# A change to a kernel

A Trainium2 kernel in raw Bass. Each change is traced through the code before it is run; then its result is given, and at the end why.

## The inputs

The reference program's inputs, by name, type and shape:

~~~text
L0_attn_x: float32 [16, 256, 128]
L0_attn_W_attn: float32 [128, 384]
L0_attn_b_attn: float32 [384]
L0_attn_W_proj: float32 [128, 128]
L0_attn_b_proj: float32 [128]
L0_attn_bias_table: float32 [32, 16]
L0_ffn_base_w: float32 [128, 128]
L0_ffn_base_b: float32 [128]
L0_ffn_lora_A: float32 [128, 8]
L0_ffn_lora_B: float32 [8, 8, 128]
L0_ffn_router_w: float32 [8, 128]
L0_ffn_router_b: float32 [8]
L1_attn_Wq: float32 [512, 128]
L1_attn_Wk: float32 [512, 128]
L1_attn_Wv: float32 [1024, 128]
L1_attn_Wg: float32 [1024, 128]
L1_attn_Wo: float32 [128, 1024]
L1_attn_gn_weight: float32 [1024]
L1_attn_gn_bias: float32 [1024]
L1_ffn_router_w: float32 [16, 128]
L1_ffn_bias: float32 [16]
L1_ffn_gate_w: float32 [16, 128, 128]
L1_ffn_up_w: float32 [16, 128, 128]
L1_ffn_down_w: float32 [16, 128, 128]
L1_ffn_sh_gate_w: float32 [128, 256]
L1_ffn_sh_up_w: float32 [128, 256]
L1_ffn_sh_down_w: float32 [256, 128]
~~~

## The kernel

This version passes the check below. Parts that the changes do not touch are left out, as marked.

~~~python
from contextlib import ExitStack
import concourse.bass as bass
from concourse import mybir
P = 128
F32 = mybir.dt.float32
F32R = mybir.dt.float32r
BF16 = mybir.dt.bfloat16
ALU = mybir.AluOpType
ACT = mybir.ActivationFunctionType
AX = mybir.AxisListType
BATCHES, T, C = 16, 256, 128
TILES = BATCHES * T // P
# ... lines 13 to 21 left out
    most = max(lead for lead, _ in stages)
    assert most <= units
    for step in range(-most, 0):
        for lead, emit in stages:
# ... lines 26 to 33 left out
        for lead, emit in stages:
# ... lines 35 to 49 left out
        first = taken[0]
# ... lines 51 to 59 left out
def ffn_lora_phase(nc, tag, banks, used, x_res, ident, neg_half, w, background, x_first=None, x_rest=None, split=None):
    U = 4
    with ExitStack() as ctx:
        def sb(name, shape, dt=F32):
            return ctx.enter_context(nc.sbuf_tensor(f"{tag}_{name}", shape, dt))
        bank = bank_taker(banks)
        def sem(name):
            return new_sem(nc, used, f"{tag}_{name}")
# ... lines 68 to 79 left out
        gate = sb("gate", [P, 2, GROUP, LORA_E], BF16)
# ... lines 81 to 85 left out
        ps_o = bank([LORA_ROWS + 1, 2, GT])
# ... lines 87 to 92 left out
        om_transposed, omT_ready, y_ready, x_updated = sem("om_transposed"), sem("omT_ready"), sem("y_ready"), sem("x_updated")
        block = ctx.enter_context(nc.Block())
        def count(it, u, back=0):
            return it * U + (u + 1 - back)
        def wait_free(engine, semaphore, value):
            if not isinstance(value, int) or value > 0:
                engine.wait_ge(semaphore, value)
# ... lines 100 to 123 left out
            def normalise(it, u):
                p = u % 2
                xg = x_group(it, u)
                dve.wait_ge(rstd_done, count(it, u))
                wait_free(dve, xn_transposed, count(it, u, 2))
                for j in range(GROUP):
                    last = dve.tensor_scalar(xn[:, p, j, :], xg[:, j, :], mv[:, p, j, 0:1], rstd[:, p, j:j + 1],
                                             ALU.subtract, ALU.mult)
                last.then_inc(xn_ready, 1)
# ... lines 133 to 255 left out
def moe_phase(nc, tag, banks, used, x_res, ident, neg_half, w, slots, y_rows, background, split=None, finish=None):
    with ExitStack() as ctx:
        def sb(name, shape, dt=F32):
            return ctx.enter_context(nc.sbuf_tensor(f"{tag}_{name}", shape, dt))
# ... lines 260 to 265 left out
        def sb(name, shape, dt=F32):
            return ctx.enter_context(nc.sbuf_tensor(f"{tag}_{name}", shape, dt))
        bank = bank_taker(banks)
        def sem(name):
            return new_sem(nc, used, f"{tag}_{name}")
# ... lines 271 to 276 left out
        rows = sb("rows", [P, TILES, ROW])
        x_hi = sb("x_hi", [P, GROUPS, GT], F32R)
        x_lo = sb("x_lo", [P, GROUPS, GT], F32R)
# ... lines 280 to 287 left out
        first = sb("first", [P, SG])
# ... lines 289 to 327 left out
        ps_a, ps_y = bank([P, 512]), bank([P, GT])
# ... lines 329 to 337 left out
        x_hi_ready, x_split, logits_ready, score_ready = sem("x_hi_ready"), sem("x_split"), sem("logits_ready"), sem("score_ready")
# ... lines 339 to 341 left out
        hu_ready, gated_ready, act_ready, act_transposed = sem("hu_ready"), sem("gated_ready"), sem("act_ready"), sem("act_transposed")
        actT_ready, down_done, shared_added = sem("actT_ready"), sem("down_done"), sem("shared_added")
        block = ctx.enter_context(nc.Block())
        def wait_free(engine, semaphore, value):
            if value > 0:
                engine.wait_ge(semaphore, value)
# ... lines 348 to 394 left out
                    lambda: dve.tensor_tensor(biased[:, :, :], score[:, :, :], w["bias"][:, :].unsqueeze(1).to_broadcast([P, SEG, MOE_E]), ALU.add),
# ... lines 396 to 569 left out
            def normalise(g):
                act.wait_ge(shift_done, g + 1)
                for j in range(g * GROUP, (g + 1) * GROUP):
                    last = act.activation(rows[:, j, 0:C], x_res[:, j, :], ACT.Identity, bias=shift[:, j:j + 1], scale=rstd[:, j:j + 1])
                last.then_inc(xn_ready, 1)
# ... lines 575 to 687 left out
        def sb(name, shape, dt=F32):
            return ctx.enter_context(nc.sbuf_tensor(f"{tag}_{name}", shape, dt))
        bank = bank_taker(banks)
        def sem(name):
            return new_sem(nc, used, f"{tag}_{name}")
        taken = sb("taken", [P, RB, ROW])
        x_hi = sb("block_x_hi", [P, 2, P], F32R)
        x_lo = sb("block_x_lo", [P, 2, P], F32R)
# ... lines 696 to 699 left out
        back = sb("back", [P, TILES, C])
        ps_h, ps_u, ps_a = bank([P, 2, 512]), bank([P, 2, 512]), bank([P, 2, 512])
        ps_x, ps_y = bank([P, 512])[:, 0:P], bank([P, 512])[:, 0:C]
# ... lines 703 to 705 left out
        x_transposed, x_hi_ready, x_split = sem("block_transposed"), sem("block_hi_ready"), sem("block_split")
        h_ready, u_ready, gated_ready, act_ready = sem("block_h_ready"), sem("block_u_ready"), sem("block_gated_ready"), sem("block_act_ready")
        act_transposed, actT_by_act, actT_by_dve = sem("block_act_transposed"), sem("actT_by_act"), sem("actT_by_dve")
        down_done, y_copied, x_updated = sem("block_down_done"), sem("y_copied"), sem("x_updated")
        block = ctx.enter_context(nc.Block())
        def wait_free(engine, semaphore, value):
            if value > 0:
                engine.wait_ge(semaphore, value)
# ... lines 714 to 850 left out
BATCH_TILES = T // P
HEAD_GROUPS = HEADS // 4
SLOTS = 4
WIDTH = 3 * P
NUM_BUCKETS, MAX_DISTANCE = 32, 128
MASKED = -1.0e30
def attention_phase(nc, tag, banks, used, x_res, ident, neg_half, w, background):
    GU = 2
    U = GU * HEADS
    Z, PR = 4, 8
    SCALE = HEAD_D ** -0.5
    with ExitStack() as ctx:
        def sb(name, shape, dt=F32):
            return ctx.enter_context(nc.sbuf_tensor(f"{tag}_{name}", shape, dt))
        bank = bank_taker(banks)
        def sem(name):
            return new_sem(nc, used, f"{tag}_{name}")
# ... lines 868 to 873 left out
        x_hi, x_lo = sb("x_hi", [P, GU, T], F32R), sb("x_lo", [P, GU, T], F32R)
# ... lines 875 to 885 left out
        ps_s, ps_p = bank([P, 2, 512]), bank([P, 2, 512])
        ps_qk, ps_av, ps_heads = bank([P, 2, T]), bank([P, 512])[:, 0:T], bank([P, 512])
        ps_heads = ps_heads[:, 0:T].rearrange("p (j i d) -> p j i d", j=BATCH_TILES, d=32)
        ps_f = bank([P, 512])
        ps_x = ps_v = ps_yT = ps_out = ps_f[:, 0:T]
        ones_set = sem("ones_set")
        stats_done, aggr_done, eps_added, rstd_done, xn_ready = (sem(n) for n in ("stats_done", "aggr_done", "eps_added", "rstd_done", "xn_ready"))
        xn_transposed, xnT_ready, v_projected, v_ready = (sem(n) for n in ("xn_transposed", "xnT_ready", "v_projected", "v_ready"))
        qk_projected, qk_copied, qk_hi_done, stack_ready = (sem(n) for n in ("qk_projected", "qk_copied", "qk_hi_done", "stack_ready"))
        scores_ready, biased_done, shifted0, shifted1 = (sem(n) for n in ("scores_ready", "biased_done", "shifted0", "shifted1"))
        z_transposed, prob_ready, av_done, avT_ready, inv_done, y_ready = (sem(n) for n in ("z_transposed", "prob_ready", "av_done", "avT_ready", "inv_done", "y_ready"))
        heads_transposed = sem("heads_transposed")
        x_hi_ready, x_split, x_biased = sem("x_hi_ready"), sem("x_split"), sem("x_biased")
        y_transposed, yT_ready, out_ready, x_updated = (sem(n) for n in ("y_transposed", "yT_ready", "out_ready", "x_updated"))
        block = ctx.enter_context(nc.Block())
        def unit(it, k, back=0):
            return it * U + (k + 1 - back)
        def seq(it, k, back=0):
            return it * GU + (k // HEADS + 1 - back)
        def wait_free(engine, semaphore, value):
            if not isinstance(value, int) or value > 0:
                engine.wait_ge(semaphore, value)
        def per_seq(at, emit):
            def stage(it, k):
                if k % HEADS == at:
                    emit(it, k)
            return stage
# ... lines 913 to 917 left out
            def stage(it, k):
                if k % 4 == 3:
                    emit(it, k)
            return stage
        def fours(it, k, back=0):
            return it * (U // 4) + (k // 4 + 1 - back)
        def hg_count(it, k, hg, back=0):
# ... lines 925 to 943 left out
            def normalise(it, k):
                p = k // HEADS % GU
                xs = x_seq(it, k)
                dve.wait_ge(rstd_done, seq(it, k))
                wait_free(dve, xn_transposed, seq(it, k, 1))
                for j in range(BATCH_TILES):
                    last = dve.tensor_scalar(xn[:, j, :], xs[:, j, :], mv[:, p, j, 0:1], rstd[:, p, j:j + 1],
                                             ALU.subtract, ALU.mult)
                last.then_inc(xn_ready, 1)
# ... lines 953 to 1061 left out
        def _(pe):
# ... lines 1063 to 1068 left out
            def project_v(it, k):
                p = k // HEADS % GU
                pe.wait_ge(xnT_ready, seq(it, k))
                for j in range(BATCH_TILES):
                    last = pe.matmul(ps_v[:, j * C:(j + 1) * C], xnT[:, p, j * P:(j + 1) * P], w["v_w"][:, :], start=True, stop=True)
                last.then_inc(v_projected, 1)
            def project_qk(it, k, hg):
                p = k // HEADS % GU
                if hg == 0:
                    pe.wait_ge(x_split, seq(it, k))
                wait_free(pe, qk_copied, hg_count(it, k, hg, 1))
                for i in range(2):
                    w_hi, w_lo = w["qk_hi"][:, i, hg, :], w["qk_lo"][:, i, hg, :]
                    pe.matmul(ps_qk[:, i, :], w_hi, x_hi[:, p, :], start=True, stop=False)
                    pe.matmul(ps_qk[:, i, :], w_hi, x_lo[:, p, :], start=False, stop=False)
                    last = pe.matmul(ps_qk[:, i, :], w_lo, x_hi[:, p, :], start=False, stop=True)
                last.then_inc(qk_projected, 1)
# ... lines 1086 to 1094 left out
            def transpose_z(it, k):
                pe.wait_ge(shifted0, unit(it, k))
                pe.wait_ge(shifted1, unit(it, k))
                wait_free(pe, prob_ready, unit(it, k, 2))
                for j in range(3):
                    last = pe.transpose(ps_p[:, k % 2, j * P:(j + 1) * P], z[:, k % Z, j * P:(j + 1) * P], ident[:, :])
                last.then_inc(z_transposed, 1)
            def attend(it, k):
# ... lines 1103 to 1110 left out
                for i in range(4):
                    pr, rows = prob[:, (k - 3 + i) % PR, :], slice(32 * i, 32 * i + 32)
                    last = pe.matmul(ps_av[rows, P:T], v_aug[:, p, 1, 4 * hg + i, :], pr[:, T:], start=False, stop=True, skip_group_check=True)
                last.then_inc(av_done, 1)
            def transpose_heads(it, k):
                pe.wait_ge(avT_ready, fours(it, k))
                wait_free(pe, y_ready, fours(it, k, 1))
                for j in range(BATCH_TILES):
                    last = pe.transpose(ps_heads[:, j].rearrange("p i d -> p (i d)"), avT[:, k // 4 % 2, j * P:(j + 1) * P], ident[:, :])
                last.then_inc(heads_transposed, 1)
            def transpose_y(it, k):
                pe.wait_ge(y_ready, fours(it, k))
                ahead = seq(it, k, -2)
                pe.wait_ge(v_ready, min(ahead, BATCHES) if isinstance(ahead, int) else ahead)
# ... lines 1125 to 1127 left out
            def project_out(it, k):
                pe.wait_ge(yT_ready, seq(it, k))
                for j in range(BATCH_TILES):
                    last = pe.matmul(ps_out[:, j * C:(j + 1) * C], yT[:, j * P:(j + 1) * P], w["proj_w"][:, :], start=True, stop=True)
                last.then_inc(out_ready, 1)
# ... lines 1133 to 1148 left out
def attention_weights(nc, ctx):
    def sb(name, shape, dt=F32):
        return ctx.enter_context(nc.sbuf_tensor(name, shape, dt))
# ... lines 1152 to 1166 left out
def flip_bias(nc, banks, used, w, weights_loaded, spread):
# ... lines 1168 to 1171 left out
    rows, out = flat(w["reversed_rows"]), flat(w["rel_bias"])
    with nc.Block() as block:
        @block.scalar
        def _(act):
            act.wait_ge(weights_loaded, len(ATTENTION_LOADS) * 16)
            act.mul(w["q_bias"], w["q_bias"], HEAD_D ** -0.5)
            act.copy(flat(w["qk_hi"]), flat(w["qk_w"])).then_inc(hi_done, 1)
            for n in range(0, chunks, 2):
                act.wait_ge(flipped, n + 1)
                act.copy(out[:, n * 512:(n + 1) * 512], ps[:, n, :]).then_inc(done, 1)
# ... lines 1182 to 1190 left out
        @block.tensor
        def _(pe):
            pe.wait_ge(weights_loaded, len(ATTENTION_LOADS) * 16)
            pe.wait_ge(spread, 16)
            for n in range(chunks):
# ... lines 1196 to 1207 stand in the diff
        bank = bank_taker(banks)
        def sem(name):
            return new_sem(nc, used, f"{tag}_{name}")
        stats = sb("stats", [P, 2, BATCH_TILES, 6])
        mv = sb("mv", [P, 2, BATCH_TILES, 2])
        var_eps = sb("var_eps", [P, 2, BATCH_TILES])
# ... lines 1214 to 1296 stand in the diff
                last.then_inc(stats_done, 1)
                dve.wait_ge(stats_done, seq(it, k))
                dve.nop(nofuse=True)
# ... lines 1300 to 1307 stand in the diff
                for j in range(BATCH_TILES):
                    last = dve.tensor_scalar(xn[:, j, :], xs[:, j, :], mv[:, p, j, 0:1], rstd[:, p, j:j + 1],
# ... lines 1310 to 1495 stand in the diff
    inv_freq = f(1.0) / f(10000.0) ** (np.arange(0, RET_D, 2, dtype=f) / f(RET_D))
    freqs = np.arange(T, dtype=f)[:, None] * inv_freq[None]
    emb = np.concatenate([freqs, freqs], axis=1).T
    sign = np.where(np.arange(RET_D) < RET_D // 2, f(-1), f(1))[:, None]
    cos_sin = np.concatenate([np.tile(np.cos(emb), (2, 1)), np.tile(np.sin(emb) * sign, (2, 1))], axis=1)
# ... lines 1501 to 1503 left out
    full = np.where(rel[None] >= 0, np.exp2(np.maximum(rel, 0)[None] * log_gamma[:, None, None]), f(0)) * f(RET_D ** -0.5)
    decay = np.concatenate([full[:, :P, :], full[:, P:, P:]], axis=2)
    return cos_sin.astype(f), decay.transpose(1, 0, 2).reshape(P, RET_H * WIDTH).astype(f)
def retention_weights(nc, ctx):
    def sb(name, shape, dt=F32):
# ... lines 1509 to 1515 stand in the diff
    width = stage.shape[1] // parts
    def on_scalar(act, i):
        at = slice(i * width, (i + 1) * width)
        act.wait_ge(loaded[i], 16)
        act.copy(hi[:, at], stage[:, at]).then_inc(hi_done, 1)
    def on_pool(pool, i):
        at = slice(i * width, (i + 1) * width)
# ... lines 1523 to 1525 left out
def in_last_iteration(engine, iterations, parts, emit):
    def stage(it, k):
        if isinstance(it, int) and it == iterations - 1 and k < parts:
            emit(engine, k)
    return stage
MOE_COLUMNS = 2 * (MOE_E + MOE_SHARED) * MOE_F
MOE_ROUTED = MOE_E * MOE_F
MOE_PARTS, RET_PARTS = 4, 16
def build(nc, d, out):
    with ExitStack() as ctx:
        def sb(name, shape, dt=F32):
            return ctx.enter_context(nc.sbuf_tensor(name, shape, dt))
        def sem(name):
            return ctx.enter_context(nc.semaphore(name))
        banks = ctx.enter_context(nc.psum_tensor("banks", [P, 8, 512], F32))
        x_res = sb("x_res", [P, TILES, C])
        ident = sb("ident", [P, P])
        neg_half = sb("neg_half", [P, 8])
# ... lines 1544 to 1550 left out
        before = sb("before", [P, MOE_G * MOE_G])
# ... lines 1552 to 1565 left out
        gate, up, shared_up = ((moe_hi[:, lo:hi], moe_lo[:, lo:hi]) for lo, hi in
# ... lines 1567 to 1572 left out
        with ExitStack() as attn_ctx:
            attn = attention_weights(nc, attn_ctx)
            with nc.Block() as block:
                @block.sync
                def _(sync):
                    first = FIRST_GROUPS * GROUP
                    sync.dma_start(x_res[:, 0:first, :], x_rows[:, 0:first, :]).then_inc(x_first, 16)
# ... lines 1580 to 1583 left out
                def _(act):
                    act.dma_start(attn["table"][:, :], d["bias_table"]).then_inc(table_loaded, 16)
                    act.dma_start(attn["hot"][:, :], d["bias_hot"]).then_inc(table_loaded, 16)
                    act.dma_start(ident[:, :], d["ident"]).then_inc(first_loaded, 16)
# ... lines 1588 to 1590 left out
                    first = FIRST_GROUPS * GROUP
                    act.dma_start(x_res[:, first:, :], x_rows[:, first:, :]).then_inc(x_rest, 16)
                    act.wait_ge(distances_ready, 1)
                    act.copy(attn["by_distance"][:, :], banks[0:HEADS, 0, :]).then_inc(distances_copied, 1)
# ... lines 1595 to 1619 left out
        with ExitStack() as stage_ctx:
            stage = stage_ctx.enter_context(nc.sbuf_tensor("moe_stage", [P, MOE_COLUMNS], F32))
# ... lines 1622 to 1624 left out
            def load_moe(sync, x_updated):
                for dst, name in moe_loads:
                    sync.dma_start(dst, d[name]).then_inc(moe_loaded, 16)
                for i in range(MOE_PARTS):
                    at = slice(i * MOE_COLUMNS // MOE_PARTS, (i + 1) * MOE_COLUMNS // MOE_PARTS)
                    sync.dma_start(stage[:, at], d["moe_w"][:, at]).then_inc(moe_part_loaded[i], 16)
            split_hi, split_lo = weight_split(nc, used, "moe", stage, moe_hi, moe_lo, moe_part_loaded, MOE_PARTS)
            def split_on_scalar(act, i):
                if i == 0:
                    act.wait_ge(moe_loaded, len(moe_loads) * 16)
                    act.copy(router_hi[:, :], router[:, :]).then_inc(router_split, 1)
# ... lines 1636 to 1644 left out
        with ExitStack() as ret_ctx:
            ret = retention_weights(nc, ret_ctx)
            with ExitStack() as stage_ctx:
                stage = stage_ctx.enter_context(nc.sbuf_tensor("ret_stage", [P, RET_COLUMNS], F32))
                def load_retention(sync):
                    for i in range(RET_PARTS):
                        at = slice(i * RET_COLUMNS // RET_PARTS, (i + 1) * RET_COLUMNS // RET_PARTS)
                        sync.dma_start(stage[:, at], d["ret_w"][:, at]).then_inc(ret_part_loaded[i], 16)
# ... lines 1653 to 1660 left out
        def store_x(sync, x_updated):
            for g in range(GROUPS):
                sync.wait_ge(x_updated, g + 1)
                rows = slice(g * GROUP, (g + 1) * GROUP)
                sync.dma_start(out_rows[:, rows, :], x_res[:, rows, :]).then_inc(out_stored, 16)
            sync.wait_ge(out_stored, GROUPS * 16)
        moe_phase(nc, "moe2", banks, used, x_res, ident, neg_half, moe | filled(1), d["slots"][1], d["y_rows"], lambda sync: None, finish=store_x)
def kernel(**inputs):
# ... lines 1669 to 1671 left out
    def arr(name):
        return np.asarray(inputs[name])
    host = {
# ... lines 1675 to 1686 left out
    host["moe_bias"] = np.tile(arr("L1_ffn_bias")[None], (P, 1))
    host["moe_before"] = np.tile(np.tril(np.ones((MOE_G, MOE_G), np.float32), -1).reshape(1, -1), (P, 1))
# ... lines 1689 to 1694 left out
    host["v_w"] = wa[:, 2 * C:]
    host["qk_bias"] = np.concatenate([stacked(ba[None, i * C:(i + 1) * C]).reshape(HEAD_GROUPS, P).T for i in range(2)], axis=1)
    slot = np.arange(P) // HEAD_D % SLOTS
    host["lo_slots"] = np.stack([slot // 2, slot % 2], axis=1).astype(np.float32)
    host["v_bias"] = np.tile(ba[None, 2 * C:], (P, 1))
    host["proj_w"], host["proj_bias"] = arr("L0_attn_W_proj"), np.tile(arr("L0_attn_b_proj")[None], (P, 1))
    host["bias_table"] = np.concatenate([arr("L0_attn_bias_table"), np.ones((1, HEADS), np.float32)])
    host["bias_hot"] = bucket_one_hot()
# ... lines 1703 to 1709 stand in the diff
    dram = {k: nc.dram_tensor(f"in_{k}", list(v.shape), F32, kind="ExternalInput").ap() for k, v in host.items()}
    out = nc.dram_tensor("out", [TILES * P, C], F32, kind="ExternalOutput").ap()
    dram["scratch"] = nc.dram_tensor("scratch", [HEADS, 2 * T], F32).ap()
    dram["slots"] = [nc.dram_tensor(f"slots{i}", [SLOT_ROWS, ROW], F32).ap() for i in range(2)]
    dram["y_rows"] = nc.dram_tensor("y_rows", [TOKENS + P, C], F32).ap()
    build(nc, dram, out)
    r = run_bass_kernel_spmd(nc, [{f"in_{k}": v for k, v in host.items()}], core_ids=[0])
    return r.results[0]["out"].reshape(BATCHES, T, C)
~~~

## The check

Each version is built for the chip and then run in the instruction-level simulator with its race detector on. The run must end, and the outputs must be finite and agree with the reference within bounds. A version can fail by a data race, a semaphore race, a deadlock, NaN or inf, wrong values, a read of memory that it has not written, or a refusal by the build. The simulator fills memory that was never written with NaN and refuses most reads of bytes that still belong to an earlier tile. The race detector takes semaphore waits and drains, with what follows from them, as order. Queue order serves between TensorE's matmuls and transposes, except in the row-tile case below; on another engine it does not order a compute instruction's write after an earlier compute instruction's read, whatever the distance. It also counts as data races, when nothing orders them, two engines on one PSUM bank and 32-partition quadrant, reads included; two matmuls from different row tiles of one tiling mode into one bank and quadrant; and two Pool instructions in which different Q7 cores both read or both write the same 16 partitions, the cores being counted from each operand's start partition. A wait on an engine's compute instruction covers its earlier compute instructions. Most reads of SBUF or PSUM bytes last written under another tensor's name are refused, padding included.

## Change 1, to the kernel above

~~~diff
--- before.py
+++ after.py
@@ -1196,12 +1196,11 @@
                 pe.matmul(ps[:, n, :], w["flip"][:, :], rows[:, n * 512:(n + 1) * 512], start=True, stop=True).then_inc(flipped, 1)
 RET_H, RET_D, RET_V = 8, 64, 128
 RET_COLUMNS = 2 * RET_H * RET_D + 2 * RET_H * RET_V
-VG_JOBS = 8
+RET_PAIRS = RET_H // 2
 def retention_phase(nc, tag, banks, used, x_res, ident, neg_half, w):
-    GU = 4
-    U = GU * RET_H
-    RING = 4
-    TWINS, PAIRS = 4, 2
+    GU = 2
+    U = GU * RET_PAIRS
+    GATES = 4
     with ExitStack() as ctx:
         def sb(name, shape, dt=F32):
             return ctx.enter_context(nc.sbuf_tensor(f"{tag}_{name}", shape, dt))
@@ -1214,83 +1213,69 @@
         rstd = sb("rstd", [P, 2, BATCH_TILES])
         xn = sb("xn", [P, BATCH_TILES, C])
         x_hi, x_lo = sb("x_hi", [P, 2, T], F32R), sb("x_lo", [P, 2, T], F32R)
-        twins = sb("twins", [P, TWINS, 2, 2, T])
-        turned = sb("turned", [P, 2, 2, T])
-        rotated = sb("rotated", [P, PAIRS, 2, T])
+        twins = sb("twins", [P, 2, 2, 2, T])
+        turned = sb("turned", [P, 2, 2, 2, T])
+        rotated = sb("rotated", [P, 2, 2, T])
         value = sb("value", [P, 2, BATCH_TILES, RET_H, RET_V])
-        gate = sb("gate", [P, 2, BATCH_TILES, RET_H, RET_V])
-        decayed = sb("decayed", [P, 2, WIDTH])
-        head_stats = sb("head_stats", [P, RING, BATCH_TILES, 6])
-        head_mv = sb("head_mv", [P, RING, BATCH_TILES, 2])
-        head_var = sb("head_var", [P, RING, BATCH_TILES])
-        head_rstd = sb("head_rstd", [P, RING, BATCH_TILES])
-        normed = sb("normed", [P, 2, BATCH_TILES, RET_V])
-        head_shift = sb("head_shift", [P, RING, BATCH_TILES])
-        weighted = sb("weighted", [P, RING, BATCH_TILES, RET_V])
-        affine = sb("affine", [P, 2, BATCH_TILES, RET_V])
-        zT = sb("zT", [P, BATCH_TILES, RET_H, P])
-        ps_r, ps_s, ps_o = bank([P, 2, 512]), bank([P, 2, 512]), bank([P, 2, 512])
-        ps_g = bank([P, 512])
-        ps_f = bank([P, 512])
-        ps_x = ps_out = ps_f[:, 0:T]
+        gate = sb("gate", [P, GATES, 2, T])
+        decayed = sb("decayed", [P, 2, 2, WIDTH])
+        head_stats = sb("head_stats", [P, 2, 4, 6])
+        head_mv = sb("head_mv", [P, 2, 4, 2])
+        head_var = sb("head_var", [P, 2, 4])
+        head_rstd = sb("head_rstd", [P, 2, 4])
+        head_shift = sb("head_shift", [P, 2, 4])
+        normed = sb("normed", [P, 2, 4, RET_V])
+        affine = sb("affine", [P, 2, 2, T])
+        z = sb("z", [P, 2, 2, T])
+        ps_a, ps_b, ps_s = bank([P, 512]), bank([P, 512]), bank([P, 2, 512])
+        ps_o, ps_z = bank([P, 2, 512]), bank([P, 512])
+        ps_out = bank([P, 512])[:, 0:T]
+        ps_x = ps_b[:, 0:T]
         stats_done, aggr_done, eps_added, rstd_done, xn_ready = (sem(n) for n in ("stats_done", "aggr_done", "eps_added", "rstd_done", "xn_ready"))
         xn_transposed, x_hi_ready, x_split = sem("xn_transposed"), sem("x_hi_ready"), sem("x_split")
-        plain_ready, swapped_even, swapped_odd = sem("plain_ready"), sem("swapped_even"), sem("swapped_odd")
-        swapped = (swapped_even, swapped_odd)
-        rot_projected, turned_ready, rotated_ready = sem("rot_projected"), sem("turned_ready"), sem("rotated_ready")
-        vg_projected, vg_ready = sem("vg_projected"), sem("vg_ready")
+        qk_projected, plain_ready, turned_ready, rotated_ready = (sem(n) for n in ("qk_projected", "plain_ready", "turned_ready", "rotated_ready"))
+        swapped = [sem("swapped0"), sem("swapped1")]
+        v_projected, value_ready, gate_projected, gate_ready = (sem(n) for n in ("v_projected", "value_ready", "gate_projected", "gate_ready"))
         scores_ready, decayed_ready, heads_ready = sem("scores_ready"), sem("decayed_ready"), sem("heads_ready")
         head_stats_done, head_aggr_done, head_eps_added, head_rstd_done = (sem(n) for n in ("head_stats_done", "head_aggr_done", "head_eps_added", "head_rstd_done"))
-        head_shift_done = sem("head_shift_done")
-        normed_ready, weighted_done, affine_ready, gated_ready = (sem(n) for n in ("normed_ready", "weighted_done", "affine_ready", "gated_ready"))
-        z_transposed, zT_ready, out_ready, x_updated = (sem(n) for n in ("z_transposed", "zT_ready", "out_ready", "x_updated"))
+        head_shift_done, normed_ready, normed_transposed, affine_ready = (sem(n) for n in ("head_shift_done", "normed_ready", "normed_transposed", "affine_ready"))
+        z_ready, out_added, x_updated = sem("z_ready"), sem("out_added"), sem("x_updated")
         block = ctx.enter_context(nc.Block())
-        def unit(it, k, back=0):
+        def pair(it, k, back=0):
             return it * U + (k + 1 - back)
         def seq(it, k, back=0):
-            return it * GU + (k // RET_H + 1 - back)
+            return it * GU + (k // RET_PAIRS + 1 - back)
         def wait_free(engine, semaphore, value):
             if not isinstance(value, int) or value > 0:
                 engine.wait_ge(semaphore, value)
+        def wait_ahead(engine, semaphore, value, most):
+            engine.wait_ge(semaphore, min(value, most) if isinstance(value, int) else value)
         def per_seq(at, emit):
             def stage(it, k):
-                if k % RET_H == at:
+                if k % RET_PAIRS == at:
                     emit(it, k)
             return stage
-        def pieces(tile, emit):
-            def stage(it, k):
-                if k % 4 == 3:
-                    emit(it, k, tile)
-            return stage
-        def piece(it, k, tile, back=0):
-            return (it * (U // 4) + k // 4) * BATCH_TILES + (tile + 1 - back)
         def x_seq(it, k):
-            return x_res[:, bass.ds((it * GU + k // RET_H) * BATCH_TILES, BATCH_TILES), :]
+            return x_res[:, bass.ds((it * GU + k // RET_PAIRS) * BATCH_TILES, BATCH_TILES), :]
         def swaps(it, k, back=0):
-            return (it * (U // 4) + k // 4 + 1 - back) * 4 * 16
+            return (it * (U // 2) + k // 2 + 1 - back) * 4 * 16
+        PAIRS_IN_ALL = BATCHES * RET_PAIRS
         @block.sync
         def _(sync):
             def swap_halves(it, k):
-                r, half = k // 2 % TWINS, RET_D // 2
-                sync.wait_ge(plain_ready, unit(it, k))
-                wait_free(sync, swapped[k // 2 % 2], swaps(it, k, 1))
+                r, half = k % 2, RET_D // 2
+                sync.wait_ge(plain_ready, pair(it, k))
+                wait_free(sync, swapped[r], swaps(it, k, 1))
                 for to, at in ((0, half), (half, 0)):
                     for head in range(2):
                         src = slice(head * RET_D + at, head * RET_D + at + half)
                         dst = slice(head * RET_D + to, head * RET_D + to + half)
-                        sync.dma_start(twins[dst, r, 1], twins[src, r, 0]).then_inc(swapped[k // 2 % 2], 16)
-            def per_pair(emit):
-                def stage(it, k):
-                    if k % 2 == 1:
-                        emit(it, k)
-                return stage
-            software_pipeline(sync, BATCHES // GU, U, [
-                (16, per_pair(swap_halves))])
+                        sync.dma_start(twins[dst, r, 1], twins[src, r, 0]).then_inc(swapped[r], 16)
+            software_pipeline(sync, BATCHES // GU, U, [(5, swap_halves)])
         @block.vector
         def _(dve):
-            dve.nop(nofuse=True).then_inc(x_updated, 1)
             def layernorm(it, k):
-                p = k // RET_H % 2
+                p = k // RET_PAIRS % 2
                 xs = x_seq(it, k)
                 for j in range(BATCH_TILES):
                     last = dve.bn_stats(stats[:, p, j, :], xs[:, j, :])
@@ -1300,8 +1285,8 @@
                 for j in range(BATCH_TILES):
                     last = dve.bn_aggr(mv[:, p, j, :], stats[:, p, j, :])
                 last.then_inc(aggr_done, 1)
-            def normalise(it, k):
-                p = k // RET_H % 2
+            def normalise_x(it, k):
+                p = k // RET_PAIRS % 2
                 xs = x_seq(it, k)
                 dve.wait_ge(rstd_done, seq(it, k))
                 wait_free(dve, xn_transposed, seq(it, k, 1))
@@ -1310,186 +1295,189 @@
                                              ALU.subtract, ALU.mult)
                 last.then_inc(xn_ready, 1)
             def split_x(it, k):
-                p = k // RET_H % 2
+                p = k // RET_PAIRS % 2
                 dve.wait_ge(x_hi_ready, seq(it, k))
                 dve.tensor_tensor(x_lo[:, p, :], ps_x, x_hi[:, p, :].bitcast(F32), ALU.subtract).then_inc(x_split, 1)
             def turn(it, k):
-                dve.wait_ge(swapped[k // 2 % 2], swaps(it, k))
-                wait_free(dve, rotated_ready, unit(it, k, 2))
-                dve.tensor_tensor(turned[:, k % 2], twins[:, k // 2 % TWINS, :, k % 2, :], w["cos_sin"][:, :, :], ALU.mult).then_inc(turned_ready, 1)
+                shape = [P, 2, 2, T]
+                dve.wait_ge(swapped[k % 2], swaps(it, k))
+                wait_free(dve, rotated_ready, pair(it, k, 2))
+                dve.tensor_tensor(turned[:, k % 2], twins[:, k % 2], w["cos_sin"][:, :, :].unsqueeze(2).to_broadcast(shape), ALU.mult).then_inc(turned_ready, 1)
             def decay(it, k):
-                dve.wait_ge(scores_ready, unit(it, k))
-                wait_free(dve, heads_ready, unit(it, k, 2))
-                dve.tensor_tensor(decayed[:, k % 2, :], ps_s[:, k % 2, 0:WIDTH], w["decay"][:, k % RET_H, :],
-                                  ALU.mult).then_inc(decayed_ready, 1)
+                h = k % RET_PAIRS * 2
+                dve.wait_ge(scores_ready, pair(it, k))
+                wait_free(dve, heads_ready, pair(it, k, 2))
+                dve.tensor_tensor(decayed[:, k % 2], ps_s[:, :, 0:WIDTH], w["decay"][:, h:h + 2, :], ALU.mult).then_inc(decayed_ready, 1)
             def head_statistics(it, k):
-                r = k % RING
-                dve.wait_ge(heads_ready, unit(it, k))
-                for j in range(BATCH_TILES):
-                    last = dve.bn_stats(head_stats[:, r, j, :], ps_o[:, k % 2, j * RET_V:(j + 1) * RET_V])
+                r = k % 2
+                dve.wait_ge(heads_ready, pair(it, k))
+                for i in range(4):
+                    last = dve.bn_stats(head_stats[:, r, i, :], ps_o[:, r, i * RET_V:(i + 1) * RET_V])
                 last.then_inc(head_stats_done, 1)
-                dve.wait_ge(head_stats_done, unit(it, k))
+                dve.wait_ge(head_stats_done, pair(it, k))
                 dve.nop(nofuse=True)
-                for j in range(BATCH_TILES):
-                    last = dve.bn_aggr(head_mv[:, r, j, :], head_stats[:, r, j, :])
+                for i in range(4):
+                    last = dve.bn_aggr(head_mv[:, r, i, :], head_stats[:, r, i, :])
                 last.then_inc(head_aggr_done, 1)
             def shift_of_head(it, k):
-                r = k % RING
-                dve.wait_ge(head_rstd_done, unit(it, k))
+                r = k % 2
+                dve.wait_ge(head_rstd_done, pair(it, k))
                 dve.scalar_tensor_tensor(head_shift[:, r, :], head_mv[:, r, :, 0], -1.0, head_rstd[:, r, :], ALU.mult, ALU.mult).then_inc(head_shift_done, 1)
-            def gate_head(it, k):
-                p, h = k // RET_H % 2, k % RET_H
-                dve.wait_ge(weighted_done, unit(it, k))
-                dve.tensor_tensor(affine[:, k % 2], weighted[:, k % RING], w["gn_bias"][:, h, :].unsqueeze(1).to_broadcast([P, BATCH_TILES, RET_V]),
-                                  ALU.add).then_inc(affine_ready, 1)
-                dve.wait_ge(affine_ready, unit(it, k))
-                if h % 4 == 0:
-                    dve.wait_ge(vg_ready, (it * GU + k // RET_H) * VG_JOBS + 6 + 2 * (h // 4))
-                dve.tensor_tensor(gate[:, p, :, h, :], affine[:, k % 2], gate[:, p, :, h, :], ALU.mult).then_inc(gated_ready, 1)
+            def gate_heads(it, k):
+                dve.wait_ge(affine_ready, pair(it, k))
+                dve.wait_ge(gate_ready, pair(it, k))
+                wait_free(dve, out_added, pair(it, k, 2))
+                dve.tensor_tensor(z[:, k % 2], affine[:, k % 2], gate[:, k % GATES], ALU.mult).then_inc(z_ready, 1)
             def residual(it, k):
-                dve.wait_ge(out_ready, seq(it, k, -1))
+                dve.wait_ge(out_added, pair(it, k))
                 xs = x_seq(it, k).rearrange("p j c -> p (j c)")
                 dve.tensor_tensor(xs, ps_out, xs, ALU.add).then_inc(x_updated, 1)
             software_pipeline(dve, BATCHES // GU, U, [
-                (12, turn), (19, per_seq(0, normalise)), (10, decay), (18, per_seq(0, split_x)),
-                (25, per_seq(0, layernorm)), (0, per_seq(RET_H - 1, residual)), (8, shift_of_head), (9, head_statistics),
-                (6, gate_head)])
+                (1, shift_of_head), (3, decay), (6, per_seq(0, split_x)), (4, turn), (2, head_statistics), (1, gate_heads),
+                (0, per_seq(RET_PAIRS - 1, residual)), (7, per_seq(0, normalise_x)), (8, per_seq(0, layernorm))])
         @block.gpsimd
         def _(pool):
             def inverse_std(it, k):
-                p = k // RET_H % 2
+                p = k // RET_PAIRS % 2
                 pool.wait_ge(aggr_done, seq(it, k))
                 pool.nop(nofuse=True)
                 pool.tensor_scalar(var_eps[:, p, :], mv[:, p, :, 1], LN_EPS, None, ALU.add).then_inc(eps_added, 1)
                 pool.wait_ge(eps_added, seq(it, k))
                 pool.tensor_tensor(rstd[:, p, :], var_eps[:, p, :], neg_half[:, 0:BATCH_TILES], ALU.pow).then_inc(rstd_done, 1)
             def rotate(it, k):
-                pool.wait_ge(turned_ready, unit(it, k))
-                wait_free(pool, scores_ready, unit(it, k // 2 * 2 + 1, 2 * PAIRS))
-                pool.tensor_tensor(rotated[:, k // 2 % PAIRS, k % 2, :], turned[:, k % 2, 0, :], turned[:, k % 2, 1, :],
-                                   ALU.add).then_inc(rotated_ready, 1)
+                pool.wait_ge(turned_ready, pair(it, k))
+                wait_free(pool, scores_ready, pair(it, k, 2))
+                pool.tensor_tensor(rotated[:, k % 2], turned[:, k % 2, 0], turned[:, k % 2, 1], ALU.add).then_inc(rotated_ready, 1)
             def inverse_head_std(it, k):
-                r = k % RING
-                pool.wait_ge(head_aggr_done, unit(it, k))
+                r = k % 2
+                pool.wait_ge(head_aggr_done, pair(it, k))
                 pool.nop(nofuse=True)
                 pool.tensor_scalar(head_var[:, r, :], head_mv[:, r, :, 1], LN_EPS, None, ALU.add).then_inc(head_eps_added, 1)
-                pool.wait_ge(head_eps_added, unit(it, k))
-                pool.tensor_tensor(head_rstd[:, r, :], head_var[:, r, :], neg_half[:, 0:BATCH_TILES], ALU.pow).then_inc(head_rstd_done, 1)
-            def weigh_head(it, k):
-                h = k % RET_H
-                pool.wait_ge(normed_ready, unit(it, k))
-                wait_free(pool, gated_ready, unit(it, k, RING))
-                pool.tensor_tensor(weighted[:, k % RING], normed[:, k % 2], w["gn_weight"][:, h, :].unsqueeze(1).to_broadcast([P, BATCH_TILES, RET_V]),
-                                   ALU.mult).then_inc(weighted_done, 1)
+                pool.wait_ge(head_eps_added, pair(it, k))
+                pool.tensor_tensor(head_rstd[:, r, :], head_var[:, r, :], neg_half[:, 0:4], ALU.pow).then_inc(head_rstd_done, 1)
             software_pipeline(pool, BATCHES // GU, U, [
-                (9, inverse_head_std), (25, per_seq(0, inverse_std)), (13, rotate), (8, weigh_head)])
+                (4, rotate), (2, inverse_head_std), (8, per_seq(0, inverse_std))])
         @block.scalar
         def _(act):
             def copy_x_hi(it, k):
                 act.wait_ge(xn_transposed, seq(it, k))
-                wait_free(act, vg_projected, (it * GU + k // RET_H - 1) * VG_JOBS)
-                act.copy(x_hi[:, k // RET_H % 2, :], ps_x).then_inc(x_hi_ready, 1)
+                wait_free(act, gate_projected, (it * GU + k // RET_PAIRS - 1) * RET_PAIRS)
+                act.copy(x_hi[:, k // RET_PAIRS % 2, :], ps_x).then_inc(x_hi_ready, 1)
             def copy_plain(it, k):
-                act.wait_ge(rot_projected, unit(it, k))
-                wait_free(act, turned_ready, unit(it, k // 2 * 2 + 1, 2 * TWINS))
-                act.copy(twins[:, k // 2 % TWINS, 0, k % 2, :], ps_r[:, k % 2, 0:T]).then_inc(plain_ready, 1)
-            def copy_vg(it, k):
-                p, n = k // RET_H % 2, k % RET_H
-                tile, half = n % 2, n // 2 % 2
-                act.wait_ge(vg_projected, unit(it, k))
-                if n < 4:
-                    wait_free(act, heads_ready, (it * GU + k // RET_H - 1) * RET_H)
-                    dst, func = value, ACT.Copy
-                else:
-                    wait_free(act, z_transposed, (it * GU + k // RET_H - 1) * 2 * BATCH_TILES + 1)
-                    dst, func = gate, ACT.Silu
-                act.activation(dst[:, p, tile, 4 * half:4 * half + 4, :].rearrange("p h v -> p (h v)"), ps_g[:, :], func).then_inc(vg_ready, 1)
-            def normalise_head(it, k):
-                r = k % RING
-                act.wait_ge(head_shift_done, unit(it, k))
-                wait_free(act, weighted_done, unit(it, k, 2))
-                for j in range(BATCH_TILES):
-                    last = act.activation(normed[:, k % 2, j, :], ps_o[:, k % 2, j * RET_V:(j + 1) * RET_V], ACT.Identity,
-                                          bias=head_shift[:, r, j:j + 1], scale=head_rstd[:, r, j:j + 1])
+                act.wait_ge(qk_projected, pair(it, k))
+                wait_free(act, turned_ready, pair(it, k, 2))
+                act.copy(twins[:, k % 2, 0].rearrange("p i t -> p (i t)"), ps_a[:, :]).then_inc(plain_ready, 1)
+            def copy_value(it, k):
+                p, n = k // RET_PAIRS % 2, k % RET_PAIRS
+                tile, half = n % 2, n // 2
+                act.wait_ge(v_projected, pair(it, k))
+                wait_free(act, heads_ready, (it * GU + k // RET_PAIRS - 1) * RET_PAIRS)
+                act.copy(value[:, p, tile, 4 * half:4 * half + 4, :].rearrange("p h v -> p (h v)"), ps_b[:, :]).then_inc(value_ready, 1)
+            def silu_gate(it, k):
+                act.wait_ge(gate_projected, pair(it, k))
+                wait_free(act, z_ready, pair(it, k, GATES))
+                act.activation(gate[:, k % GATES].rearrange("p i t -> p (i t)"), ps_a[:, :], ACT.Silu).then_inc(gate_ready, 1)
+            def normalise_heads(it, k):
+                r = k % 2
+                act.wait_ge(head_shift_done, pair(it, k))
+                wait_free(act, normed_transposed, pair(it, k, 2))
+                for i in range(4):
+                    last = act.activation(normed[:, r, i, :], ps_o[:, r, i * RET_V:(i + 1) * RET_V], ACT.Identity,
+                                          bias=head_shift[:, r, i:i + 1], scale=head_rstd[:, r, i:i + 1])
                 last.then_inc(normed_ready, 1)
-            def copy_zT(it, k, tile):
-                act.wait_ge(z_transposed, piece(it, k, tile, -1))
-                half = k // 4 % 2
-                if half == 0 and tile == 0:
-                    act.wait_ge(out_ready, seq(it, k))
-                act.copy(zT[:, tile, 4 * half:4 * half + 4, :].rearrange("p h t -> p (h t)"), ps_f[:, :]).then_inc(zT_ready, 1)
+            def scale_heads(it, k):
+                h = k % RET_PAIRS * 2
+                act.wait_ge(normed_transposed, pair(it, k))
+                wait_free(act, z_ready, pair(it, k, 2))
+                for i in range(2):
+                    last = act.activation(affine[:, k % 2, i, :], ps_z[:, i * T:(i + 1) * T], ACT.Identity,
+                                          bias=w["gn_bias"][:, h + i:h + i + 1], scale=w["gn_weight"][:, h + i:h + i + 1])
+                last.then_inc(affine_ready, 1)
             software_pipeline(act, BATCHES // GU, U, [
-                (18, per_seq(0, copy_x_hi)), (16, copy_plain), (8, normalise_head), (12, copy_vg),
-                (4, pieces(0, copy_zT)), (3, pieces(1, copy_zT))])
+                (1, normalise_heads), (6, per_seq(0, copy_x_hi)), (5, copy_plain), (5, copy_value), (1, scale_heads), (3, silu_gate)])
         @block.tensor
         def _(pe):
-            pe.nop(nofuse=True).then_inc(z_transposed, 1)
-            pe.nop(nofuse=True).then_inc(out_ready, 1)
+            def three_pass(out, lhs, rhs):
+                (l_hi, l_lo), (r_hi, r_lo) = lhs, rhs
+                pe.matmul(out, l_hi, r_hi, start=True, stop=False)
+                pe.matmul(out, l_hi, r_lo, start=False, stop=False)
+                return pe.matmul(out, l_lo, r_hi, start=False, stop=True)
+            def weights(column, width):
+                return [part[:, column:column + width] for part in w["projections"]]
             def transpose_x(it, k):
                 pe.wait_ge(xn_ready, seq(it, k))
-                wait_free(pe, zT_ready, (it * GU + k // RET_H - 2) * 4)
+                wait_free(pe, value_ready, pair(it, k, 2))
                 for j in range(BATCH_TILES):
                     last = pe.transpose(ps_x[:, j * P:(j + 1) * P], xn[:, j, :], ident[:, :])
                 last.then_inc(xn_transposed, 1)
-            def project_rotary(it, k):
-                p, n = k // RET_H % 2, k % RET_H
+            def project_qk(it, k):
+                p, n = k // RET_PAIRS % 2, k % RET_PAIRS
                 if n == 0:
                     pe.wait_ge(x_split, seq(it, k))
-                wait_free(pe, plain_ready, unit(it, k, 2))
-                column = (n % 2) * RET_H * RET_D + n // 2 * P
-                w_hi, w_lo = (part[:, column:column + P] for part in w["projections"])
-                out = ps_r[:, k % 2, 0:T]
-                pe.matmul(out, w_hi, x_hi[:, p, :], start=True, stop=False)
-                pe.matmul(out, w_hi, x_lo[:, p, :], start=False, stop=False)
-                pe.matmul(out, w_lo, x_hi[:, p, :], start=False, stop=True).then_inc(rot_projected, 1)
-            def project_vg(it, k):
-                p, n = k // RET_H % 2, k % RET_H
-                tile, half = n % 2, n // 2 % 2
-                column = 2 * RET_H * RET_D + (n // 4) * RET_H * RET_V + half * 512
-                w_hi, w_lo = (part[:, column:column + 512] for part in w["projections"])
-                hi, lo = (part[:, p, tile * P:(tile + 1) * P] for part in (x_hi, x_lo))
-                wait_free(pe, vg_ready, unit(it, k, 1))
-                pe.matmul(ps_g[:, :], hi, w_hi, start=True, stop=False)
-                pe.matmul(ps_g[:, :], hi, w_lo, start=False, stop=False)
-                pe.matmul(ps_g[:, :], lo, w_hi, start=False, stop=True).then_inc(vg_projected, 1)
+                if isinstance(it, int) and it * U + k < 3:
+                    wait_free(pe, plain_ready, pair(it, k, 1))
+                wait_free(pe, gate_ready, pair(it, k, 3))
+                for i in range(2):
+                    last = three_pass(ps_a[:, i * T:(i + 1) * T], weights(i * RET_H * RET_D + n * P, P), (x_hi[:, p, :], x_lo[:, p, :]))
+                last.then_inc(qk_projected, 1)
+            def project_v(it, k):
+                p, n = k // RET_PAIRS % 2, k % RET_PAIRS
+                tile, half = n % 2, n // 2
+                at = slice(tile * P, (tile + 1) * P)
+                wait_free(pe, value_ready, pair(it, k, 1))
+                if n == RET_PAIRS - 1:
+                    wait_ahead(pe, x_split, seq(it, k, -1), BATCHES)
+                three_pass(ps_b[:, :], (x_hi[:, p, at], x_lo[:, p, at]), weights(2 * RET_H * RET_D + half * 512, 512)).then_inc(v_projected, 1)
+            def project_gate(it, k):
+                p, n = k // RET_PAIRS % 2, k % RET_PAIRS
+                wait_ahead(pe, plain_ready, pair(it, k, -2), PAIRS_IN_ALL)
+                if isinstance(it, int) and pair(it, k) > PAIRS_IN_ALL - 2:
+                    pe.wait_ge(gate_ready, pair(it, k, 1))
+                for i in range(2):
+                    column = 2 * RET_H * RET_D + RET_H * RET_V + (2 * n + i) * RET_V
+                    last = three_pass(ps_a[:, i * T:(i + 1) * T], weights(column, RET_V), (x_hi[:, p, :], x_lo[:, p, :]))
+                last.then_inc(gate_projected, 1)
             def scores(it, k):
-                r, rows = k // 2 % PAIRS, slice(RET_D * (k % 2), RET_D * (k % 2) + RET_D)
-                pe.wait_ge(rotated_ready, unit(it, k // 2 * 2 + 1))
-                wait_free(pe, decayed_ready, unit(it, k, 2))
-                q, kk = rotated[rows, r, 0, :], rotated[rows, r, 1, :]
-                pe.matmul(ps_s[:, k % 2, 0:T], kk[:, 0:P], q, start=True, stop=True)
-                pe.matmul(ps_s[:, k % 2, T:WIDTH], kk[:, P:T], q[:, P:T], start=True, stop=True).then_inc(scores_ready, 1)
+                pe.wait_ge(rotated_ready, pair(it, k))
+                wait_free(pe, decayed_ready, pair(it, k, 1))
+                q, kk = rotated[:, k % 2, 0, :], rotated[:, k % 2, 1, :]
+                heads = [slice(i * RET_D, (i + 1) * RET_D) for i in range(2)]
+                for i, rows in enumerate(heads):
+                    pe.matmul(ps_s[:, i, 0:T], kk[rows, 0:P], q[rows, :], start=True, stop=True)
+                for i, rows in enumerate(heads):
+                    last = pe.matmul(ps_s[:, i, T:WIDTH], kk[rows, P:T], q[rows, P:T], start=True, stop=True)
+                last.then_inc(scores_ready, 1)
             def retain(it, k):
-                p, h = k // RET_H % 2, k % RET_H
-                pe.wait_ge(decayed_ready, unit(it, k))
-                if h % 4 == 0:
-                    pe.wait_ge(vg_ready, (it * GU + k // RET_H) * VG_JOBS + 2 + 2 * (h // 4))
-                wait_free(pe, normed_ready, unit(it, k, 2))
-                s, out = decayed[:, k % 2, :], ps_o[:, k % 2, :]
-                pe.matmul(out[:, 0:RET_V], s[:, 0:P], value[:, p, 0, h, :], start=True, stop=True)
-                pe.matmul(out[:, RET_V:2 * RET_V], s[:, P:T], value[:, p, 0, h, :], start=True, stop=False)
-                pe.matmul(out[:, RET_V:2 * RET_V], s[:, T:], value[:, p, 1, h, :], start=False, stop=True).then_inc(heads_ready, 1)
-            def transpose_z(it, k, tile):
-                pe.wait_ge(gated_ready, unit(it, k))
-                first = k % RET_H == 3 and tile == 0
-                if first:
-                    pe.wait_ge(x_updated, seq(it, k))
-                else:
-                    pe.wait_ge(zT_ready, piece(it, k, tile, 1))
+                p, n = k // RET_PAIRS % 2, k % RET_PAIRS
+                pe.wait_ge(decayed_ready, pair(it, k))
+                if n % 2 == 0:
+                    pe.wait_ge(value_ready, (it * GU + k // RET_PAIRS) * RET_PAIRS + n + 2)
+                wait_free(pe, normed_ready, pair(it, k, 2))
+                for i in range(2):
+                    s, out, h = decayed[:, k % 2, i, :], ps_o[:, k % 2, i * T:(i + 1) * T], 2 * n + i
+                    pe.matmul(out[:, 0:RET_V], s[:, 0:P], value[:, p, 0, h, :], start=True, stop=True)
+                    pe.matmul(out[:, RET_V:2 * RET_V], s[:, P:T], value[:, p, 0, h, :], start=True, stop=False)
+                    last = pe.matmul(out[:, RET_V:2 * RET_V], s[:, T:], value[:, p, 1, h, :], start=False, stop=True)
+                last.then_inc(heads_ready, 1)
+            def transpose_heads(it, k):
+                pe.wait_ge(normed_ready, pair(it, k))
+                wait_free(pe, affine_ready, pair(it, k, 1))
                 for i in range(4):
-                    last = pe.transpose(ps_f[:, i * P:(i + 1) * P], gate[:, k // RET_H % 2, tile, k % RET_H - 3 + i, :], ident[:, :])
-                last.then_inc(z_transposed, 1)
+                    last = pe.transpose(ps_z[:, i * P:(i + 1) * P], normed[:, k % 2, i, :], ident[:, :])
+                last.then_inc(normed_transposed, 1)
             def project_out(it, k):
-                pe.wait_ge(zT_ready, piece(it, k, 1))
-                ahead = seq(it, k, -3)
-                pe.wait_ge(x_split, min(ahead, BATCHES) if isinstance(ahead, int) else ahead)
-                for j in range(BATCH_TILES):
-                    for h in range(RET_H):
-                        last = pe.matmul(ps_out[:, j * P:(j + 1) * P], zT[:, j, h, :], w["out_w"][:, h, :], start=(h == 0), stop=(h == RET_H - 1))
-                last.then_inc(out_ready, 1)
+                n = k % RET_PAIRS
+                pe.wait_ge(z_ready, pair(it, k))
+                if n == 0:
+                    wait_free(pe, x_updated, seq(it, k, 1))
+                for i in range(2):
+                    for j in range(BATCH_TILES):
+                        last = pe.matmul(ps_out[:, j * P:(j + 1) * P], z[:, k % 2, i, j * P:(j + 1) * P], w["out_w"][:, 2 * n + i, :],
+                                         start=(n == 0 and i == 0 and j == 0), stop=(n == RET_PAIRS - 1 and i == 1), skip_group_check=True)
+                last.then_inc(out_added, 1)
             software_pipeline(pe, BATCHES // GU, U, [
-                (10, scores), (18, per_seq(0, transpose_x)), (2, pieces(1, transpose_z)), (17, project_rotary),
-                (0, per_seq(RET_H - 1, project_out)), (9, retain), (3, pieces(0, transpose_z)), (12, project_vg)])
+                (6, per_seq(0, transpose_x)), (3, scores), (5, project_qk), (2, retain), (5, project_v), (1, transpose_heads),
+                (3, project_gate), (0, project_out)])
 def retention_tables():
     import numpy as np
     f = np.float32
@@ -1509,7 +1497,7 @@
         return ctx.enter_context(nc.sbuf_tensor(name, shape, dt))
     return dict(projections=(sb("ret_hi", [P, RET_COLUMNS], F32R), sb("ret_lo", [P, RET_COLUMNS], F32R)), out_w=sb("ret_out_w", [P, RET_H, C]),
                 cos_sin=sb("ret_cos_sin", [P, 2, T]), decay=sb("ret_decay", [P, RET_H, WIDTH]),
-                gn_weight=sb("ret_gn_weight", [P, RET_H, RET_V]), gn_bias=sb("ret_gn_bias", [P, RET_H, RET_V]))
+                gn_weight=sb("ret_gn_weight", [RET_V, RET_H]), gn_bias=sb("ret_gn_bias", [RET_V, RET_H]))
 RETENTION_LOADS = ("out_w", "cos_sin", "decay", "gn_weight", "gn_bias")
 def weight_split(nc, used, tag, stage, hi, lo, loaded, parts):
     hi_done = new_sem(nc, used, f"{tag}_hi_done")
@@ -1703,7 +1691,7 @@
     host["flip"] = np.eye(P, dtype=np.float32)[::-1]
     host["ret_w"] = np.concatenate([arr("L1_attn_Wq"), arr("L1_attn_Wk"), arr("L1_attn_Wv"), arr("L1_attn_Wg")]).T
     host["ret_out_w"] = arr("L1_attn_Wo").reshape(C, RET_H, RET_V).transpose(2, 1, 0).reshape(RET_V, RET_H * C)
-    host["ret_gn_weight"], host["ret_gn_bias"] = (np.tile(arr(n)[None], (P, 1)) for n in ("L1_attn_gn_weight", "L1_attn_gn_bias"))
+    host["ret_gn_weight"], host["ret_gn_bias"] = (arr(n).reshape(RET_H, RET_V).T for n in ("L1_attn_gn_weight", "L1_attn_gn_bias"))
     host["ret_cos_sin"], host["ret_decay"] = retention_tables()
     host = {k: np.ascontiguousarray(v) for k, v in host.items()}
     nc = bacc.Bacc("TRN2", target_bir_lowering=False, num_devices=1)
~~~

### Trace

1. Hunks in order.
 - Constants: `RET_PAIRS = 4`, GU 4→2, U = 8, GATES = 4.
 - Buffers: twins [P,2,2,2,T], turned, rotated, decayed now per pair; zT and weighted dropped; z and affine [P,2,2,T]. PSUM: ps_a, ps_b one bank each, ps_s two, ps_o two, ps_z one, ps_out one: 8 banks.
 - Sync: swap per pair, lead 5. Vector, Pool, Scalar and Tensor stages rewritten with new leads.
 - gn_weight and gn_bias become [RET_V, RET_H], with the host arrays transposed.

2. Space and banks. 1+1+2+2+1+1 = 8 banks, and `banks` has 8. twins falls from 4·4·256 to 8·256 floats, and value is unchanged. gate falls from 2·2·8·128 = 4096 to 2048 floats, and zT (2048) goes. turned grows by 1024 floats, rotated stays at 1024, decayed grows by 768, z and affine add 1024 minus the old 512. The total shrinks.

3. software_pipeline order. Its body is mostly left out; stages carry (lead, emit), and each step runs the list in order with unit step+lead. `assert most <= units`: most is 8 and U is 8, so it holds. A stage with lead L handles unit s+L at step s.

4. Bank ps_a is shared by q/k and gate. PE at step s: project_qk(s+5), then project_gate(s+3). Order on ps_a: step -5 qk0, -4 qk1, -3 qk2 then gate0, -2 qk3 then gate1. qk(n) must follow the silu of gate(n-3): `wait_free(pe, gate_ready, pair(it, k, 3))` is n-2, which is silu 0..n-3. For n=3 the value is 1, gate 0 read. For n<3, plain_ready ≥ n covers the previous qk. gate(n) comes after qk(n+2): plain_ready ≥ n+3 means plain 0..n+2 copied. At the last, n=62 (63rd) of 64: min(65,64)=64, and `pair > 62` gives gate_ready ≥ 62, gate 61 read. n=63: gate_ready ≥ 63. Closed. The first start clears the other half's bits, but each half's chain is complete before the next half begins, so no sum is lost.

5. Can qk(n)'s plain_ready become a race in loop form? Semaphore values use register `it` in the loop. The `isinstance(it, int)` tests cover the peeled iterations; the printed lines `it == iterations - 1` in `in_last_iteration` show that the last one is an int. Only leads can move a stage into the next iteration, and project_gate's last two units, k=6 and 7, lie in it=7. The passing code uses the same int guard for `ahead`.

6. Bank ps_b is shared by ps_x and value. PE at step s: transpose_x(s+6) at sequence starts, project_v(s+5). Sequence 1 starts at unit 4: step -2 has transpose_x(4), then project_v(3). transpose_x(4) waits value_ready ≥ pair back 2 = 3: values 0..2 read. project_v(2) was issued at step -3, so that is right. project_v(3) waits value_ready ≥ 3 and, as n=3, x_split ≥ seq+1 = 2, so sequence 1's ps_x was read by both Act and Vector. project_v(0): value_ready is not waited, and x_split ≥ 1 comes from project_qk(0) at the same step -5, listed earlier. ps_b is safe. Vector split_x waits x_hi_ready, so Act and Vector take the bank one after the other.

7. Cycle check around x_split. PE project_v(3) at step -2 needs x_split 2, from Vector split_x(4) at Vector step -2, and Act copy_x_hi(4) at Act step -2. Vector at step -2 lists shift_of_head(-1, none), decay(1), split_x(4). decay(1) needs scores(1) at PE step -2, listed second, before project_v(3). scores(1) needs rotated 1, then turn(1), which Vector emits at step -3: fine. Its other wait, decayed_ready ≥ 1, is decay(0) at Vector step -3. Scalar step -2 lists normalise_heads(-1), copy_x_hi(4), copy_plain(3). copy_x_hi's gate_projected wait for sequence 1 is 0; for sequence 2 it is 4, gate 3, PE step 0, with copy at step 2. Fine. transpose_x(4) needs xn, from normalise_x(4) at Vector step -3, which needs rstd from Pool at step -4, from layernorm at Vector step -4. Pool step -4 runs rotate(0) first, needing turn(0) at Vector step -4. Vector's layernorm(4) is last at step -4, after turn(0). turn(0) needs swap(0) at Sync step -5 from plain 0, Act step -5. Closed.

8. Steady state, step s. PE: scores(s+3), qk(s+5), retain(s+2), project_v(s+5), transpose_heads(s+1), project_gate(s+3), project_out(s).
 - qk(s+5) needs gate_ready s+3, i.e. silu(s+2), Act step s-1: fine.
 - scores(s+3) needs rotate(s+3), Pool step s-1, and decay(s+2), Vector s-1.
 - retain(s+2) needs decay(s+2) at Vector s-1, normed(s) at Act s-1.
 - transpose_heads(s+1) needs normalise_heads(s+1) at Act step s, the first Act item; it needs shift_of_head(s+1), Vector step s first, from Pool inverse_head_std(s+1) at step s-1, from statistics(s+1) at Vector s-1. It also needs affine s, scale_heads(s), Act s-1.
 - project_gate(s+3) needs plain_ready of s+5, Act step s item 3, after qk(s+5).
 - project_out(s) needs z(s) from gate_heads(s), Vector step s-1, which needs affine(s), Act s-1, and gate(s).
 Vector decay(s+3) needs scores(s+3) and heads_ready s+2. head_statistics(s+2) needs retain(s+2); the PE reaches it after qk(s+5). gate_heads(s+1) needs affine(s+1) from Act step s item 5, after copy_value(s+5), which needs PE project_v(s+5), which at n=3 needs split_x(s+6), listed earlier on Vector. Then transpose_heads(s+1) on PE. No cycle. residual(s) needs out_added.
 - Pool rotate(s+4) needs turn(s+4), Vector step s.

9. Buffer reuse. twins: copy_plain(n) waits turned_ready n-1, i.e. turn(n-2). The swap of n writes slot 1; turn(n-2) was read before plain(n). turned: turn waits rotated n-2. rotated: rotate waits scores n-2. decayed: heads n-2. normed: normed_transposed n-2. affine: z_ready n-2. z: out_added n-2. gate: z n-4.
 - head_shift(n) overwrites n-2's, read by normalise_heads(n-2). shift waits only head_rstd_done n. The chain is head_rstd(n) ← aggr(n) ← stats(n) ← heads_ready(n) ← PE normed_ready n-2. Ordered. head_rstd and head_mv follow the same chain: Pool's head_var read and Vector's shift(n-2) come before normed(n-2).
 - head_stats: bn_stats(n) writes after bn_aggr(n-2); heads(n) ← normed(n-2) ← shift(n-2) ← aggr(n-2). Ordered.
 - value(seq p): heads_ready of (seq-1)·4 means seq-2 done. x_hi: gate_projected of seq-2; PE's earlier matmuls are covered. x_lo by split_x ← x_hi_ready.
 - stats, mv and rstd at p: layernorm(seq) follows normalise_x(seq-2) on Vector by queue only; layernorm's x stats write versus bn_aggr(seq-2): Vector waited rstd_done(seq-2) ← aggr done. mv and rstd reads by normalise_x(seq-2): closed by waits on x_hi_ready(seq-2) in split_x.

10. PSUM bank conflicts: ps_s is two banks. scores waits decayed n-1, so both banks are free. The two heads take rows 0–63 and 64–127: different row tiles, in banks i=0 and i=1, which are distinct. The second loop orders tile 0 bank 0, tile 1 bank 1. Each bank sees one row tile always. Closed. ps_o: bank r alternates; statistics by Vector on bank r before Act (through shift). retain waits normed n-2. ps_o's r=1 uses the other bank. ps_z: affine n-1.
 - ps_out: project_out with one start per sequence clears the bank; j=1's first matmul overwrites on clear bits. h,i sums accumulate. x_updated seq back 1 waits for the residual. Vector reads after out_added of the fourth pair. Correct.

11. swapped counts: swap n on parity n%2, count (it·4 + k//2 + 1)·64: pair n is the (n//2+1)th. Right. Waiting the previous 64 first. plain(n+2) by then waited turn(n). Closed.

12. Values. twins dims: [which, q/k, T]; cos_sin [P,2,T] unsqueezed at 2 gives [P,2,2,T]. rotated = turned[0]+turned[1] → [q/k,T]. Pair n column n·128 for q, 512+n·128 for k. Gate column 2·512+1024+(2n+i)·128, output transposed [v, T]; affine transposed per head likewise. normed index i = head·2+tile, ps_z columns i·128 = head·256+tile·128. gn [RET_V=128, 8] after `.reshape(RET_H, RET_V).T`: shape (128,8). The load of RETENTION_LOADS flattens unseen; if it goes through a `flat`-style helper, [P,8] passes as is, but the left-out lines decide that. x_updated lost its initial nop: wait seq back 1 now counts only real residuals. wait on x before layernorm of first: previous phase block end.

13. Self-read on Vector: gate_heads waits affine_ready from Act. head_shift reads Pool's rstd with wait and head_mv from Vector: completed via Pool's wait. normalise_x uses mv likewise. The fp32r operands keep the split pairs; the projection output widths of 256 and 512 fit a bank.

14. Weighing: the riskiest access is the shared ps_a, closed by plain_ready n+3 and gate_ready n-2; next is ps_b, closed by x_split seq+1. No failure was met on the printed lines. What remains is the left-out load of gn_weight and the pipeline's peeling. The forecast is a pass.

Verdict before the run: it passes the check (chance of passing: 77 in 100).

### Result

The version passed the check. It also gave the right result on a Trainium2 chip.

## Why change 1 passed

A near version failed with a data race:

~~~text
PsumBankConflict: PSUM bank conflict (core 0): Activation READ(banks) and the earlier PE WRITE(banks) both use PSUM bank 0, partitions 0-31, and nothing orders them: the earlier instruction is PE instruction #4252 and engine Activation is only synchronized with PE instructions through #4243.
Prior Instruction I-13965 :  PE Matmult out=[dt.float32@banks_set+256:[[4096, 128], [1, 256]]] in=[dt.float32r@ret_x_hi_set:[[512, 128], [1, 256]], dt.float32r@ret_lo_set+640:[[3072, 128], [1, 128]]] start_tensor_calc=False stop_tensor_calc=True tile_size=(128, 128) tile_position=(0, 0)  update:S[ret_qk_projected]++1
[cut]
~~~

From that version to this one:

~~~diff
--- before.py
+++ after.py
@@ -1415,4 +1415,6 @@
                 if n == 0:
                     pe.wait_ge(x_split, seq(it, k))
+                if isinstance(it, int) and it * U + k < 3:
+                    wait_free(pe, plain_ready, pair(it, k, 1))
                 wait_free(pe, gate_ready, pair(it, k, 3))
                 for i in range(2):
@@ -1430,4 +1432,6 @@
                 p, n = k // RET_PAIRS % 2, k % RET_PAIRS
                 wait_ahead(pe, plain_ready, pair(it, k, -2), PAIRS_IN_ALL)
+                if isinstance(it, int) and pair(it, k) > PAIRS_IN_ALL - 2:
+                    pe.wait_ge(gate_ready, pair(it, k, 1))
                 for i in range(2):
                     column = 2 * RET_H * RET_D + RET_H * RET_V + (2 * n + i) * RET_V
~~~

The place most easily broken is the first trips of bank `ps_a`, shared by the query/key and gate projections. From pair 3 on, `wait_free(pe, gate_ready, pair(it, k, 3))` suffices: it waits for the Silu read of gate n-3, and that gate was projected only after `plain_ready` reached n, so pair n-1 had been copied out. For pairs 0 to 2 its value is -2, -1 or 0, and `wait_free` emits no wait. There `wait_free(pe, plain_ready, pair(it, k, 1))` under `it * U + k < 3` holds the matmuls of pairs 1 and 2 back; for pair 0 its value is 0 and it emits no wait.

The near version lacks that guard. Its message names a PE write with `update:S[ret_qk_projected]++1`, weights at `ret_lo_set+640` (512 + 128, so n = 1) and `x_hi` slot 0. The reader is likely `copy_plain` of pair 0. After pair 0's last projection (#4243) come three `project_v` matmuls and six of pair 1, which makes #4252, the named write.

The deciding rule, that two engines on one PSUM bank and quadrant must be ordered, comes from the check and the message. The Trainium skill's PSUM page says the same: such overlap raises `PSUM_COLLISION`, and reads mostly return wrong data. The near version on a chip: not run.

The trace in hindsight. The forecast was right. Step 4 decided it: "For n<3, plain_ready ≥ n covers the previous qk" is exactly the guard that the near version lacked.

Step 2 is false in "z and affine add 1024 minus the old 512": each holds 2·2·256 = 1024 floats, so 2048 - 512 = 1536. The total still shrinks.

Step 9 is false in "by queue only": `split_x` of the earlier sequence waits on `x_hi_ready`, as the same step then says.

Steps 3 and 5 rest on the left-out body of `software_pipeline`, and step 12 guesses at the left-out loads. The passing run settles the doubt about the gn load and the peeling for this kernel, and the chip run gave the right values.

To carry over. When two producers take turns in one PSUM bank and a steady-state wait on one implies that the other's data was read, compute that wait's value for the first trips, where it is zero or negative and orders nothing.
